# A change to a kernel

A Trainium2 kernel in raw Bass. Each change is traced through the code before it is run; then its result is given, and at the end why.

## The inputs

From the reference program:

~~~python
kernel_name = 'mk_seq_preln_d4_jaxref_r8_49b393'
~~~

The reference program's inputs, by name, type and shape:

~~~text
L0_attn_x: float32 [2, 512, 256]
L0_attn_Wq: float32 [256, 2048]
L0_attn_bq: float32 [2048]
L0_attn_Wk: float32 [256, 2048]
L0_attn_bk: float32 [2048]
L0_attn_Wv: float32 [256, 2048]
L0_attn_bv: float32 [2048]
L0_attn_Wo: float32 [2048, 256]
L0_attn_bo: float32 [256]
L0_ffn_router: float32 [256, 8]
L0_ffn_w_up_gate: float32 [8, 256, 352]
L0_ffn_w_down: float32 [8, 176, 256]
L0_ffn_shared_w_up_gate: float32 [256, 1408]
L0_ffn_shared_w_down: float32 [704, 256]
L1_attn_ln1_w: float32 [256]
L1_attn_ln1_b: float32 [256]
L1_attn_ln2_w: float32 [256]
L1_attn_ln2_b: float32 [256]
L1_attn_time_decay: float32 [256]
L1_attn_time_first: float32 [256]
L1_attn_tmk: float32 [256]
L1_attn_tmv: float32 [256]
L1_attn_tmr: float32 [256]
L1_attn_Wk: float32 [256, 256]
L1_attn_Wv: float32 [256, 256]
L1_attn_Wr: float32 [256, 256]
L1_attn_Wo: float32 [256, 256]
L1_attn_cmk: float32 [256]
L1_attn_cmr: float32 [256]
L1_attn_Wck: float32 [1024, 256]
L1_attn_Wcv: float32 [256, 1024]
L1_attn_Wcr: float32 [256, 256]
L1_ffn_wg: float32 [256, 8]
L1_ffn_fc1_w: float32 [8, 256, 1024]
L1_ffn_fc1_b: float32 [8, 1024]
L1_ffn_fc2_w: float32 [8, 1024, 256]
L1_ffn_fc2_b: float32 [8, 256]
L2_attn_norm_w: float32 [256]
L2_attn_in_proj_w: float32 [1024, 256]
L2_attn_conv_w: float32 [512, 1, 4]
L2_attn_conv_b: float32 [512]
L2_attn_x_proj_w: float32 [33, 512]
L2_attn_dt_w: float32 [512, 1]
L2_attn_dt_b: float32 [512]
L2_attn_A_log: float32 [512, 16]
L2_attn_D_param: float32 [512]
L2_attn_out_proj_w: float32 [256, 512]
L2_ffn_w_gate_up: float32 [2048, 256]
L2_ffn_w_proj: float32 [256, 1024]
L3_attn_wq: float32 [256, 256]
L3_attn_wk: float32 [256, 64]
L3_attn_wv: float32 [256, 64]
L3_attn_wo: float32 [256, 256]
L3_ffn_Wr: float32 [16, 256]
L3_ffn_bias: float32 [16]
L3_ffn_Wg: float32 [16, 256, 128]
L3_ffn_Wu: float32 [16, 256, 128]
L3_ffn_Wd: float32 [16, 128, 256]
L3_ffn_sWg: float32 [256, 128]
L3_ffn_sWu: float32 [256, 128]
L3_ffn_sWd: float32 [128, 256]
~~~

## The kernel

This version passes the check below. Parts that the changes do not touch are left out, as marked.

~~~python
from contextlib import ExitStack
import concourse.bass as bass
from concourse import mybir
import numpy as np
F32 = mybir.dt.float32
F32R = mybir.dt.float32r
BF16 = mybir.dt.bfloat16
U32 = mybir.dt.uint32
ALU = mybir.AluOpType
ACT = mybir.ActivationFunctionType
AX = mybir.AxisListType
P = 128
BATCH, SEQ, DM = 2, 512, 256
TOK = BATCH * SEQ
TT = TOK // P
KT = DM // P
ST = SEQ // P
# ... lines 18 to 30 left out
    def step(self, ins):
        ins.then_inc(self.sem, 1)
        self.n = self.n + 1
    def sync(self):
        self.eng.wait_ge(self.sem, self.n)
def build(nc, t, out):
    ctx = ExitStack()
    with ctx:
        def sb(name, shape, dt=F32):
            return fixed.take(name, shape, dt)
        def sem(name):
            return ctx.enter_context(nc.semaphore(name))
        psum = ctx.enter_context(nc.psum_tensor("psum", [P, 8, 512], F32))
        bank = [psum[:, i, :] for i in range(8)]
        class Region:
            def __init__(self, start, size):
                self.start, self.at, self.end = start, start, start + size
            def take(self, name, shape, dt=F32):
                here = self.at
                self.at += (int(np.prod(shape[1:])) * mybir.dt.size(dt) + 31) // 32 * 32
                assert self.at <= self.end, (name, self.at - self.start)
                return nc.alloc_sbuf_tensor_at(name, shape, dt, offset=here)
            def fresh(self):
                return Region(self.start, self.end - self.start)
# ... lines 55 to 57 left out
        w_odd = Region(w_even.end, 52 * 1024 + 128)
        work = Region(w_odd.end, nc.sbuf_usable_end - w_odd.end)
        def early(n, least):
            return isinstance(n, int) and n < least
        ident = sb("ident", [P, P])
# ... lines 63 to 72 left out
        before = sb("before", [P, P], BF16)
# ... lines 74 to 78 left out
        xnT = sb("xnT", [P, KT, TOK])
# ... lines 80 to 88 left out
        s_cols_mm = sem("columns_turned")
        s_cols = sem("columns_ready")
# ... lines 91 to 93 left out
        s_turn = sem("ln_feature_tile_turned")
        s_xT0 = sem("ln_feature_tile0_ready")
        s_xT1 = sem("ln_feature_tile1_ready")
        s_out = sem("output_stored")
# ... lines 98 to 123 left out
        s_exp = sem("a0_exp_done")
        s_inv = sem("a0_reciprocal_ready")
        s_prob = sem("a0_prob_ready")
        s_pT_mm = sem("a0_prob_turned")
        s_pT0, s_pT1 = sem("a0_probT_s0_ready"), sem("a0_probT_rest_ready")
        s_o_mm = sem("a0_pv_product")
# ... lines 130 to 136 stand in the diff
        TERMS = [(k, *parts) for k in range(KT) for parts in PARTS]
        routings = Count()
        routing_sems = [sem("router_loaded"), sem("router_product"), sem("logit_difference_ready"), sem("logit_exp_ready"),
                        sem("choice_ready"), sem("positions_product"), sem("weights_of_tokens_ready")]
        s_g_high, s_g_low = sem("gated_weights_high_ready"), sem("gated_weights_low_ready")
        s_xhi = sem("x_high_ready")
        s_xlo = sem("x_low_ready")
        s_hT_low = sem("gated_hiddenT_low_ready")
        def to_split(g):
            pieces = [(g.gu[:, k], g.gu_parts[0][:, k], g.gu_parts[1][:, k]) for k in range(KT)]
            for c, r in enumerate(g.rows):
                n = g.pairs + (g.single if c == 0 else 0)
                pieces.append((g.dn[0:r, 0:n, c], g.dn_parts[0][0:r, 0:n, c], g.dn_parts[1][0:r, 0:n, c]))
            return pieces
        gated_sems = [sem("gated_weights_loaded"), sem("gated_gate_up_product"), sem("gated_silu_ready"),
                      sem("gated_hidden_ready"), sem("gated_hidden_turned"), sem("gated_hiddenT_ready"),
                      sem("gated_half_product"), sem("gated_half_added")]
        def routing(g, w, wo_, ranks):
            name, routed, g.ranks = g.name, g.routed, ranks
            g.router = wo_.take(f"{name}_router", [P, KT, routed])
            g.logits = w.take(f"{name}_logits", [P, TT, routed])
            g.top = w.take(f"{name}_top", [P, TT, 8])
            g.top_at = w.take(f"{name}_top_at", [P, TT, 8], U32)
            g.top_f = w.take(f"{name}_top_f", [P, TT, 2])
            g.first = w.take(f"{name}_first", [P, TT, routed])
            g.second = w.take(f"{name}_second", [P, TT, routed])
            g.chosen = w.take(f"{name}_chosen", [P, 2, ranks * TT, routed], BF16)
            g.weight = w.take(f"{name}_weight", [P, TT, g.experts])
            g.tmp = [w.take(f"{name}_tmp{i}", [P, TT, routed]) for i in range(3)]
            g.small = [w.take(f"{name}_small{i}", [P, TT]) for i in range(5)]
            g.s_router, g.s_logits, g.s_diff, g.s_exp, g.s_chosen, g.s_count, g.s_weight = routing_sems
            g.turn = routings.next() + 1
        def gated(name, routed, shared, hidden, wo_, before_=None):
            g = Gated()
            g.name, g.routed, g.experts, g.hidden = name, routed, routed + shared, hidden
            g.pairs, g.single = g.experts // 2, g.experts % 2
            g.rows = [min(P, 2 * hidden - c) for c in range(0, 2 * hidden, P)]
            w = work.fresh()
            def parted(what, shape):
                at = wo_.at
                return (wo_.take(f"{name}_{what}", shape), w.take(f"{name}_{what}_high", shape, F32R),
                        nc.alloc_sbuf_tensor_at(f"{name}_{what}_low", shape, F32R, offset=at))
            g.gu, *g.gu_parts = parted("gate_up", [P, KT, g.experts, 2 * hidden])
            g.dn, *g.dn_parts = parted("down", [P, g.pairs + g.single, len(g.rows), DM])
            g.x_parts = [w.take(f"{name}_x_{c}", [P, KT, TOK], F32R) for c in ("high", "low")]
            routing(g, w, wo_, 1)
            g.silu = [w.take(f"{name}_silu{i}", [P, 2, hidden]) for i in range(2)]
            g.h = [w.take(f"{name}_h{i}", [P, len(g.rows) * P]) for i in range(2)]
            g.hT_parts = [[w.take(f"{name}_hT_{c}{i}", [P, len(g.rows) * P], F32R) for i in range(2)] for c in ("high", "low")]
            g.s_w, g.s_gu, g.s_silu, g.s_h, g.s_turn, g.s_hT, g.s_acc, g.s_res = gated_sems
            g.steps0 = 2 * (before_.pairs + before_.single) * ST if before_ else 0
            g.half0 = 2 if before_ else 0
            g.pieces0 = len(to_split(before_)) if before_ else 0
            g.loads = 27 if before_ else 12
            return g
        ffn0 = gated("f0", 8, 4, 176, w_odd.fresh())
# ... lines 193 to 244 left out
        s_w1 = sem("stage_weights_loaded")
        LOADED = {"m1": 16 * 7, "m2": 16 * 12, "a3": 16 * 16, "f3_router": 16 * 18}
# ... lines 247 to 269 left out
        ex.name, ex.routed, ex.experts = "f1", EXPERTS1, EXPERTS1
        w, wo_ = work.fresh(), w_odd.fresh()
# ... lines 272 to 290 left out
        share = w.take("f1_share", [P, 2, TT])
# ... lines 292 to 308 left out
        s_cleared = sem("f1_slot_rows_cleared_or_m2_c_rows_stored")
# ... lines 310 to 322 left out
        STATE, TAPS = 16, 4
# ... lines 324 to 475 left out
        for c, (tile_, b) in enumerate(((0, 0), (None, 0), (0, 1), (None, 1), (1, 0), (1, 1))):
            toks = slice(b * SEQ, (b + 1) * SEQ)
            if tile_ is None:
                QK3.append(((k_high3[:, toks], k_low3[:, toks]), 4 + c % 4, 1.0))
            else:
                QK3.append(((q_high3[:, tile_, toks], q_low3[:, tile_, toks]), 4 + c % 4, SCALE3))
# ... lines 482 to 491 stand in the diff
                for v in range(2):
                    step(v, v, 0)
                start = 1
            with eng.Fori(start, STATE * (half + 1) // 2) as i:
                for v in range(2):
                    step(2 * i + v, v, i)
        def walk(eng, g, step, end):
            for half in range(2):
                for j in range(ST):
                    step(half, 0, j)
                with eng.Fori(1, g.pairs) as q:
                    for j in range(ST):
                        step(half, q, j)
                if g.single:
# ... lines 506 to 511 left out
        def _(sp):
# ... lines 513 to 539 left out
            sp.dma_start(g.router[:], t["L0_ffn_router"].rearrange("(k p) e -> p k e", p=P)).then_inc(g.s_router, 16)
            for k in range(KT):
                sp.dma_start(g.gu[:, k, 0:8, :], t["L0_ffn_w_up_gate"].rearrange("e (k p) m -> k p e m", p=P)[k]).then_inc(g.s_w, 16)
# ... lines 543 to 578 left out
            sp.wait_ge(s_res, ADDED["m1"])
            sp.wait_ge(s_zeros, 1)
            sp.dma_start(slot_rows.rearrange("(p s) d -> p s d", p=P), taken[:, 0, 0:1, :].broadcast_to([P, 2 * TT, DM])
                         ).then_inc(s_cleared, 16)
            load_ternary(0)
            sp.dma_start(fc2_b[:], t["L1_ffn_fc2_b"].rearrange("(a e) d -> a e d", a=1).broadcast_to([P, EXPERTS1, DM])).then_inc(s_rows_b, 16)
# ... lines 585 to 591 left out
            for e in range(EXPERTS1):
# ... lines 593 to 604 left out
                elif e == 6:
                    sp.dma_start(in_raw[:], rows("L2_attn_in_proj_w")).then_inc(s_w1, 16)
                    sp.dma_start(out_raw[:], rows("L2_attn_out_proj_w")).then_inc(s_w1, 16)
                    sp.dma_start(xp_raw[:], t["L2_attn_x_proj_w"]).then_inc(s_w1, 16)
                    sp.dma_start(A_raw[:], rows("L2_attn_A_log")).then_inc(s_w1, 16)
                    sp.dma_start(conv_w[:], t["L2_attn_conv_w"].rearrange("(m p) a c -> p m (a c)", p=P)).then_inc(s_w1, 16)
            sp.wait_ge(s_bc, 1)
            sp.dma_start(c_rows, bc_f[STATE:2 * STATE, :]).then_inc(s_cleared, 16)
            sp.wait_ge(s_cleared, 32)
            for N in range(2 * STATE):
                if N >= 2:
                    sp.wait_ge(s_hc, 2 * N - 2)
                n = N % STATE
                sp.dma_start(c_wide[N % 2][:], c_rows[n:n + 1, :].broadcast_to([P, TOK])).then_inc(s_cw[N % 2], 16)
            sp.wait_ge(s_wt, len(turns1) + len(turns2) + len(turns6))
# ... lines 620 to 626 stand in the diff
                    for e in (0, 8):
                        loads3.append((g.gu[:, k, e:e + 8, c * P:(c + 1) * P], src[:, e:e + 8], g.s_w))
                    src = t["L3_ffn_" + shared].rearrange("(k p) m -> k p m", p=P)[k]
                    loads3.append((g.gu[:, k, 16, c * P:(c + 1) * P], src, g.s_w))
            for q in (0, 4):
                src = t["L3_ffn_Wd"].rearrange("(q c) p d -> p q c d", c=2)
                loads3.append((g.dn[:, q:q + 4, :, :], src[:, q:q + 4], g.s_w))
            loads3.append((g.dn[:, 8, 0, :], t["L3_ffn_sWd"], g.s_w))
            def stack(n):
                g, b, u = n // BATCH, n % BATCH, n % STACKS3
                toks = slice(b * SEQ, (b + 1) * SEQ)
                high, low = (part[32 * (g % 4):32 * (g % 4) + 32, g // 4, toks].bitcast(F32) for part in (q_high3, q_low3))
                for c, src in enumerate((high, low, high)):
                    sp.dma_start(q_stack3[u][32 * c:32 * c + 32, :].bitcast(F32), src).then_inc(s_stack3[u], 16)
                for c, part in enumerate((k_high3, k_high3, k_low3)):
# ... lines 642 to 646 left out
            for n in range(UNITS3):
# ... lines 648 to 652 left out
                    sp.wait_ge(s_low3, 6)
                if n >= STACKS3:
                    sp.wait_ge(s_scT3, NJ3 * (n + 1 - STACKS3))
                stack(n)
# ... lines 657 to 665 stand in the diff
            ch.step(pool.memset(ident[:], 0.0))
            ch.step(pool.memset(mask_bf[:], 0.0))
            ch.step(pool.memset(maskT_bf[:], 0.0))
            ch.sync()
            ch.step(pool.affine_select(ident[:], ident[:], pattern=[[-1, P]], base=0, channel_multiplier=1,
# ... lines 671 to 676 left out
            ch.step(pool.tensor_copy(ident_bf[:], ident[:]))
# ... lines 678 to 691 left out
            def put_tokens():
                pool.wait_ge(s_cleared, 16)
                pool.wait_ge(s_norm, TT * 6)
                pool.wait_ge(ex.s_weight, ex.turn)
# ... lines 696 to 724 left out
            def spread_and_states():
# ... lines 726 to 729 left out
                for c in range(3):
                    ins = pool.affine_select(select[:], select[:], pattern=[[-1, 2 * STATE], [0, P]], base=-2 * STATE * c,
# ... lines 732 to 735 left out
                ins.then_inc(s_const, 1)
# ... lines 737 to 747 left out
            def clear_stacks():
# ... lines 749 to 754 left out
                for c in range(2):
                    for u in range(STACKS3):
                        rows = k_stack3[u][96:128]
                        ins = pool.affine_select(rows, rows.bitcast(F32), pattern=[[-1, REP3], [0, SEQ]], base=-REP3 * c,
# ... lines 759 to 761 left out
                        else:
                            ins.then_inc(s_clear3, 1)
                    ch.sync()
                pool.wait_ge(s_clear3, STACKS3)
            def clear_v():
                pool.wait_ge(s_res, ADDED["f2"])
# ... lines 768 to 770 left out
            def low_parts(g):
                for n, (value, high, low) in enumerate(to_split(g)):
                    pool.wait_ge(s_g_high, g.pieces0 + n + 1)
                    pool.tensor_tensor(low, value, high.bitcast(F32), ALU.subtract).then_inc(s_g_low, 1)
            pool.wait_ge(s_const, 1)
            ln_rstd(0)
            for n in range(1, LNS):
# ... lines 778 to 785 stand in the diff
                if n == 7:
                    spread_and_states()
                if n == 8:
                    clear_stacks()
# ... lines 790 to 800 left out
        def _(pe):
            def ln_turn(n, src, m=None):
                for b in range(BATCH):
                    for k in range(KT):
# ... lines 805 to 809 left out
                        mm.then_inc(s_turn, 1)
            pe.wait_ge(s_const, 1)
            pe.wait_ge(s_rows, 16 * 5)
            pe.transpose(bank[7][:, 0:112], rows_a[:], ident[0:112, 0:112]).then_inc(s_cols_mm, 1)
# ... lines 814 to 904 left out
            def open_sums(c):
                pe.matmul(bank[c], ones_bf[0:1, :], zero_row[:], start=True, stop=True)
            def route(g, n, bias=None):
                pe.wait_ge(s_xT0, 2 * n + 2)
                pe.wait_ge(s_xT1, 2 * n + 2)
                pe.wait_ge(g.s_router, 16 * g.turn)
                for j in range(TT):
                    if bias is not None:
                        pe.matmul(bank[7][:, j * g.routed:(j + 1) * g.routed], ones_row[:], bias[:], start=True, stop=False)
                    for k in range(KT):
                        mm = pe.matmul(bank[7][:, j * g.routed:(j + 1) * g.routed], xnT[:, k, j * P:(j + 1) * P],
                                       g.router[:, k, :], start=(k == 0 and bias is None), stop=(k == KT - 1))
                mm.then_inc(g.s_logits, 1)
            def count_before(g):
                n = g.ranks * TT * g.routed
                pe.wait_ge(g.s_chosen, g.turn)
# ... lines 921 to 926 stand in the diff
                pe.wait_ge(s_g_low, g.pieces0 + KT)
                pe.wait_ge(s_xlo, 6 if g.half0 else 1)
                def at(half, q, j, back):
                    if j >= back:
# ... lines 931 to 934 left out
                def chunks(q):
                    return [(0, g.hidden)] if g.single and isinstance(q, int) and q == g.pairs else list(enumerate(g.rows))
                def gate_up(half, q, j, s):
                    pe.wait_ge(g.s_h, s - 1) if not (isinstance(s, int) and s < 2) else None
                    e_n = 1 if isinstance(q, int) and q == g.pairs else 2
                    for e in range(e_n):
                        for n, (k, x_, w_) in enumerate(TERMS):
# ... lines 942 to 946 left out
                def turn(half, q, j, s):
# ... lines 948 to 950 left out
                    mm.then_inc(g.s_turn, 1)
                def down(half, q, j, s):
                    pe.wait_ge(g.s_hT, s + 1)
                    pe.wait_ge(s_hT_low, s + 1)
# ... lines 955 to 965 left out
                def step(half, q, j):
                    stage(gate_up, half, q, j, 0)
                    stage(turn, half, q, j, 1)
                    stage(down, half, q, j, 2)
                for half in range(2):
                    if half:
                        pe.wait_ge(g.s_res, 2 * g.half0 + 2)
                    for c in (6, 7):
                        open_sums(c)
                    pe.wait_ge(s_g_low, g.pieces0 + len(to_split(g)))
# ... lines 976 to 1087 left out
            def state_space2():
# ... lines 1089 to 1124 left out
                def add_state(N, c):
                    pe.wait_ge(s_hc, 2 * N + c + 1)
                    for b in range(BATCH):
                        mm = pe.matmul(bank[2 * c + b], ident[:], hc2[c][:, b, :], start=False, stop=True,
                                       skip_group_check=True)
# ... lines 1130 to 1190 left out
            def attention3():
# ... lines 1192 to 1238 left out
                def turned_scores(n, i):
# ... lines 1240 to 1248 left out
                    for h, j in enumerate(heads):
                        pe.matmul(o[:, h], k_stack3[u][:, j, s0:s0 + P], q_stack3[u][:, s0:], start=(h == 0), stop=False,
                                  skip_group_check=True)
                    pe.matmul(o[:, :, 0:P], ident_bf[:], maskT_bf[:].unsqueeze(1).broadcast_to([P, len(heads), P]),
                              start=False, stop=True, skip_group_check=True).then_inc(s_scT3, 1)
                def attend(n, s):
# ... lines 1255 to 1261 left out
                    for j in range(REP3):
# ... lines 1263 to 1265 left out
                        mm = pe.matmul(bank[6][32 * j:32 * j + 32, s * P:], v_all3[:, b * ST + s, g, :],
                                       probT3[n % 2][:, at:at + wide], start=(s == 0), stop=(s == ST - 1), tile_position=(0, 32 * j),
                                       skip_group_check=True)
# ... lines 1269 to 1301 left out
                for b in range(BATCH):
                    for k in range(KT):
                        for j in range(ST):
                            mm = pe.transpose(bank[2 * b + k][:, j * P:(j + 1) * P], o3[:, b * ST + j, k * P:(k + 1) * P], ident[:])
# ... lines 1306 to 1308 left out
            def experts3():
                g = ffn3
                pe.wait_ge(s_res, ADDED["a3"])
                pe.wait_ge(s_w1, LOADED["f3_router"])
                for k in range(KT):
# ... lines 1314 to 1322 stand in the diff
            count_before(ffn0)
            gated_layer(ffn0)
            recurrence1()
            ln_turn(5, xn)
            route(ex, 2)
# ... lines 1328 to 1332 left out
            experts3()
        @block.scalar
        def _(act):
            def ln_copy(m):
                for b in range(BATCH):
                    act.wait_ge(s_turn, KT * BATCH * m + KT * b + 1)
                    act.copy(xnT[:, 0, b * SEQ:(b + 1) * SEQ], bank[2 * b][:]).then_inc(s_xT0, 1)
            ln_copy(0)
            with act.Fori(0, HEADS0 // 2) as i:
                for u in range(2):
                    for b in range(BATCH):
                        n = 4 * i + 2 * u + b
                        act.wait_ge(s_v_mm, n + 1)
                        act.copy(v0[:, b], bank[2][:].rearrange("p (j d) -> p j d", j=ST)).then_inc(s_v, 1)
                        for r, j in enumerate((3, 2, 0, 1)):
                            if j != 0:
                                act.wait_ge(s_nmax, 3 * n + min(r, 2) + 1)
                            act.activation(prob[:, T_AT[j]:T_AT[j] + (j + 1) * P],
                                           bank[3 + T_AT[j] // 512][:, T_AT[j] % 512:T_AT[j] % 512 + (j + 1) * P],
                                           ACT.Exp, bias=nmax[:, j:j + 1], accum_out=rsum[:, j:j + 1]).then_inc(s_exp, 1)
                        act.wait_ge(s_pT_mm, 3 * n + 1)
                        act.copy(probT[:, 0:512], bank[0][:]).then_inc(s_pT0, 1)
            def high_parts(g, m):
                act.wait_ge(g.s_w, 16 * g.loads)
                if g.half0:
                    act.wait_ge(s_oT3_mm, 4)
                else:
                    act.wait_ge(s_wo_mm, 4)
                for value, high, low in to_split(g):
                    act.copy(high, value).then_inc(s_g_high, 1)
                ln_copy(m)
                plain = 2 * (6 if g.half0 else 2)
                act.wait_ge(s_xT0, plain)
                act.wait_ge(s_xT1, plain)
                act.copy(g.x_parts[0][:], xnT[:]).then_inc(s_xhi, 1)
            def gated_layer(g):
                steps = (g.pairs + g.single) * ST
                def step(half, q, j):
                    s = g.steps0 + half * steps + q * ST + j
                    e_n = 1 if isinstance(q, int) and q == g.pairs else 2
                    act.wait_ge(g.s_gu, s + 1)
                    act.activation(g.silu[j % 2][:, 0:e_n, :], psum[:, 2 * (j % 2):2 * (j % 2) + e_n, 0:g.hidden],
                                   ACT.Silu).then_inc(g.s_silu, 1)
                    if not (isinstance(q, int) and q == 0 and j == 0):
                        turned(s - 1, (j + 1) % 2, g.pairs if isinstance(q, int) and q == g.pairs and j > 0 else None)
                def turned(s, odd, q=None):
                    n = P if q is not None and g.single else len(g.rows) * P
                    act.wait_ge(g.s_turn, s + 1)
                    act.copy(g.hT_parts[0][odd][:, 0:n], bank[4 + odd][:, 0:n]).then_inc(g.s_hT, 1)
                walk(act, g, step, lambda half: turned(g.steps0 + (half + 1) * steps - 1, 1, g.pairs))
# ... lines 1383 to 1393 left out
            def shifted(m, wname, bname):
                for b in range(BATCH):
                    act.wait_ge(s_turn, KT * BATCH * m + KT * b + 1)
                    act.activation(xp[:, 0, b, 1:], bank[2 * b], ACT.Identity, scale=col_b(wname, 0),
                                   bias=col_b(bname, 0)).then_inc(s_xp[0], 1)
# ... lines 1399 to 1425 left out
            def experts1():
# ... lines 1427 to 1432 left out
                def gelu(e):
                    if e >= 2:
                        act.wait_ge(s_eo_mm, e - 1)
                    for c in range(4):
                        act.wait_ge(s_fc1_mm, 4 * e + c + 1)
                        for m in range(2):
                            at = FC1B + MT * e + 2 * c + m
                            ins = act.activation(hid1[e % 2][:, 2 * c + m, :], bank[5 + c % 2][:, m * CAP1:(m + 1) * CAP1], ACT.Gelu,
                                                 bias=cols_a[:, at:at + 1])
# ... lines 1442 to 1447 left out
            def state_space2():
# ... lines 1449 to 1469 left out
                for half in range(2):
# ... lines 1471 to 1477 left out
                    for c in range(2):
                        act.wait_ge(s_z_mm, 2 * half + c + 1)
                        act.activation(sz2[:, c].rearrange("p (b s) -> p b s", b=BATCH), psum[:, 4 + 2 * c:6 + 2 * c, :],
                                       ACT.Silu).then_inc(s_sz, 1)
            def attention3():
# ... lines 1483 to 1494 left out
                for n in range(UNITS3 + 2):
                    if 2 <= n:
# ... lines 1497 to 1499 left out
                        act.copy(pvT3[:], bank[6]).then_inc(s_pvT3, 1)
# ... lines 1501 to 1503 left out
                for c in range(4):
                    act.wait_ge(s_oT3_mm, c + 1)
                    act.copy(o3T[:, c % 2, (c // 2) * SEQ:(c // 2 + 1) * SEQ], bank[c]).then_inc(s_oT3, 1)
            def ternary2():
                copy_turned(turns6)
                for b in range(BATCH):
                    for k in range(KT):
                        act.wait_ge(s_turn, KT * BATCH * 6 + KT * b + k + 1)
                        act.copy(x_hi[:, k, b * SEQ:(b + 1) * SEQ], bank[2 * b + k]).then_inc(s_xhi, 1)
                for n in range(BATCH * MT):
# ... lines 1514 to 1517 left out
                    act.activation(silu6[i][:], bank[4 + 2 * i], ACT.Silu).then_inc(s_silu6, 1)
# ... lines 1519 to 1522 left out
                    act.copy(h_hi[i][:], h6[i][:]).then_inc(s_hhi, 1)
                    act.activation(sq6[i][:], h6[i][:], ACT.Square).then_inc(s_sq6, 1)
            recurrence1()
            experts1()
# ... lines 1527 to 1536 stand in the diff
            def ln_stats(src, j):
                ch.step(dve.bn_stats(stats[:, j, :], src[:, j, :]))
            def layernorm(n, src, dst, done=None, first=1, per=1):
                for j in range(TT):
                    if done is not None and j % 2 == 0:
# ... lines 1542 to 1544 left out
            def normalise(n, src, dst):
# ... lines 1546 to 1551 left out
                for j in range(TT):
                    dve.tensor_scalar(dst[:, j, :], src[:, j, :], meanvar[:, j, 0:1], rstd[:, j:j + 1],
                                      ALU.subtract, ALU.mult).then_inc(s_norm, 1)
            def ln_copy(m):
                for b in range(BATCH):
                    dve.wait_ge(s_turn, KT * BATCH * m + KT * b + 2)
                    dve.tensor_copy(xnT[:, 1, b * SEQ:(b + 1) * SEQ], bank[2 * b + 1][:]).then_inc(s_xT1, 1)
            dve.wait_ge(s_x, 16)
            layernorm(0, x, xn)
            dve.wait_ge(s_cols_mm, 1)
            dve.tensor_copy(cols_a[:], bank[7][:, 0:112]).then_inc(s_cols, 1)
            ln_copy(0)
            dve.wait_ge(s_cols, 1)
# ... lines 1565 to 1572 left out
            def heads(i, last=False):
                for u in range(2):
                    for b in range(BATCH):
                        n = 4 * i + 2 * u + b
                        for r, j in enumerate((3, 2, 0, 1)):
# ... lines 1578 to 1580 left out
                            ins = dve.tensor_reduce(nmax[:, j:j + 1], o, AX.X, ALU.max, negate=True)
                            if j != 2:
                                ins.then_inc(s_nmax, 1)
                        if not (last and u == 1 and b == 1):
                            keys(2 * i + (2 * u + b + 1) // 2, n + 1, (b + 1) % 2)
                        dve.wait_ge(s_exp, 4 * n + 4)
                        dve.reciprocal(rinv[:], rsum[:]).then_inc(s_inv, 1)
                        dve.wait_ge(s_inv, n + 1)
                        for r, j in enumerate((3, 2, 0, 1)):
                            o = prob[:, T_AT[j]:T_AT[j] + (j + 1) * P]
                            ins = dve.tensor_scalar(o, o, rinv[:, j:j + 1], None, ALU.mult)
# ... lines 1592 to 1612 left out
            def add_residual(n):
                for c in range(4):
                    o = x[:, 2 * c:2 * c + 2, :]
                    dve.wait_ge(s_wo_mm, c + 1)
                    dve.tensor_tensor(o, o, bank[c][:].rearrange("p (j d) -> p j d", j=2), ALU.add).then_inc(s_res, 1)
            add_residual(0)
            def pick_two(g):
                for j in range(TT):
                    ch.step(dve.max(g.top[:, j, :], g.logits[:, j, :]))
                ch.sync()
                for j in range(TT):
                    ch.step(dve.max_index(g.top_at[:, j, :], g.top[:, j, :], g.logits[:, j, :]))
                ch.sync()
                ch.step(dve.tensor_copy(g.top_f[:], g.top_at[:, :, 0:2]))
                ch.sync()
                no = expert_no[:, 0:g.routed].unsqueeze(1).broadcast_to([P, TT, g.routed])
                for c, o in enumerate((g.first, g.second)):
                    ch.step(dve.tensor_tensor(o[:], no, g.top_f[:, :, c:c + 1].broadcast_to([P, TT, g.routed]), ALU.is_equal))
                ch.sync()
            def wide(small, g):
                return small[:].unsqueeze(2).broadcast_to([P, TT, g.routed])
            def choose(g, positions=True):
                dve.wait_ge(g.s_logits, g.turn)
# ... lines 1636 to 1638 left out
                dve.tensor_tensor(g.small[0][:], g.top[:, :, 1], g.top[:, :, 0], ALU.subtract).then_inc(g.s_diff, 1)
                if positions:
# ... lines 1641 to 1648 left out
                    for e in range(g.routed):
                        ins = dve.tensor_tensor_scan(g.chosen[:, 1, 1:, e], ones_bf[:, 0:n - 1], g.chosen[:, 0, 0:n - 1, e], 0.0,
                                                     ALU.mult, ALU.add)
                        if e < g.routed - 1:
# ... lines 1653 to 1658 stand in the diff
                ch.step(dve.reciprocal(g.small[3][:], g.small[2][:]))
                ch.sync()
                ch.step(dve.tensor_tensor(g.small[4][:], g.small[1][:], g.small[3][:], ALU.mult))
                ch.step(dve.tensor_tensor(g.tmp[0][:], g.first[:], wide(g.small[3], g), ALU.mult))
# ... lines 1663 to 1670 stand in the diff
            def clear(g):
                for i in range(2):
                    ch.step(dve.memset(g.h[i][:], 0.0))
                ch.step(dve.memset(g.weight[:, :, g.routed:], 1.0))
                ch.sync()
            g = ffn0
            layernorm(1, x, xn, s_res)
            ln_copy(1)
            low_x(g)
            choose(g)
            clear(g)
            dve.wait_ge(g.s_count, g.turn)
            dve.scalar_tensor_tensor(g.weight[:, :, 0:g.routed], bank[7][:, 0:TT * g.routed].rearrange("p (j e) -> p j e", j=TT),
                                     float(CAP0), g.tmp[2][:], ALU.is_lt, ALU.mult).then_inc(g.s_weight, 1)
            dve.wait_ge(g.s_weight, g.turn)
            def gated_layer(g):
                steps = (g.pairs + g.single) * ST
                def step(half, q, j):
                    s = g.steps0 + half * steps + q * ST + j
                    e_n = 1 if isinstance(q, int) and q == g.pairs else 2
                    dve.wait_ge(g.s_silu, s + 1)
                    for e in range(e_n):
                        ins = dve.scalar_tensor_tensor(
                            g.h[j % 2][:, e * g.hidden:(e + 1) * g.hidden], g.silu[j % 2][:, e, :],
                            g.weight[:, half * ST + j, bass.ds(2 * q + e, 1)],
                            bank[2 * (j % 2) + e][:, g.hidden:2 * g.hidden], ALU.mult, ALU.mult)
                    ins.then_inc(g.s_h, 1)
                    if not (isinstance(q, int) and q == 0 and j == 0):
                        low(s - 1, (j + 1) % 2, g.pairs if isinstance(q, int) and q == g.pairs and j > 0 else None)
                def low(s, odd, q=None):
                    n = P if q is not None and g.single else len(g.rows) * P
                    dve.wait_ge(g.s_hT, s + 1)
                    dve.tensor_tensor(g.hT_parts[1][odd][:, 0:n], bank[4 + odd][:, 0:n], g.hT_parts[0][odd][:, 0:n].bitcast(F32),
                                      ALU.subtract).then_inc(s_hT_low, 1)
                def end(half):
                    low(g.steps0 + (half + 1) * steps - 1, 1, g.pairs)
                    dve.wait_ge(g.s_acc, g.half0 + half + 1)
                    for c in range(2):
                        o = x[:, half * ST + 2 * c:half * ST + 2 * c + 2, :]
                        dve.tensor_tensor(o, o, bank[6 + c].rearrange("p (j d) -> p j d", j=2), ALU.add).then_inc(g.s_res, 1)
                walk(dve, g, step, end)
            gated_layer(ffn0)
            def shifted(m, wname, bname):
                for b in range(BATCH):
                    dve.wait_ge(s_turn, KT * BATCH * m + KT * b + 2)
# ... lines 1716 to 1798 left out
            def experts1():
# ... lines 1800 to 1866 left out
                for c in range(4):
                    dve.wait_ge(s_taken[c], 16 * 4)
                    for r in range(2):
                        for j in (2 * c, 2 * c + 1):
                            ins = dve.scalar_tensor_tensor(x[:, j, :], taken[:, r, j, :], share[:, r, j:j + 1], x[:, j, :], ALU.mult, ALU.add)
# ... lines 1872 to 1880 left out
            def state_space2():
# ... lines 1882 to 1911 left out
                for c in range(CT2):
# ... lines 1913 to 1915 left out
                    for j in range(1, TAPS):
                        ch.sync()
                        ins = dve.scalar_tensor_tensor(o, xi2[c % 2][:, :, j:j + SEQ], conv_w[:, c, j:j + 1], o, ALU.mult, ALU.add)
# ... lines 1919 to 1935 left out
                def state(N, v, i):
                    for c in range(2):
# ... lines 1938 to 1944 left out
                        for b in range(BATCH):
                            ins = dve.tensor_tensor_scan(h2[c][:, b], dec2[c][:, b], bank[4 + 2 * c + b], 0.0, ALU.mult, ALU.add)
# ... lines 1947 to 1985 left out
            def ternary2():
# ... lines 1987 to 2006 left out
                for j in range(TT):
                    ins = dve.scalar_tensor_tensor(x[:, j, :], bank[j // 2][:, (j % 2) * DM:(j % 2 + 1) * DM], inv6[:, j:j + 1],
# ... lines 2009 to 2012 left out
            def attention3():
# ... lines 2014 to 2033 left out
                def max_rows(n):
                    m, parts, pieces = max3[n % 2], max_parts3[n % 2], max_of3[n % 2]
# ... lines 2036 to 2042 left out
                    dve.tensor_tensor(parts[:, :, REP3:], m[:], parts[:, :, 0:REP3].bitcast(F32), ALU.subtract).then_inc(s_mparts3, 1)
# ... lines 2044 to 2067 left out
                for c in range(4):
                    o = x[:, 2 * c:2 * c + 2, :]
                    dve.wait_ge(s_wo3_mm, c + 1)
                    dve.tensor_tensor(o, o, bank[4 + c].rearrange("p (j d) -> p j d", j=2), ALU.add).then_inc(s_res, 1)
            def experts3():
                g = ffn3
# ... lines 2074 to 2086 stand in the diff
    'L0_attn_x', 'L0_attn_Wq', 'L0_attn_bq', 'L0_attn_Wk',
    'L0_attn_bk', 'L0_attn_Wv', 'L0_attn_bv', 'L0_attn_Wo',
    'L0_attn_bo', 'L0_ffn_router', 'L0_ffn_w_up_gate', 'L0_ffn_w_down',
    'L0_ffn_shared_w_up_gate', 'L0_ffn_shared_w_down', 'L1_attn_ln1_w', 'L1_attn_ln1_b',
# ... lines 2091 to 2099 left out
    'L3_attn_wo', 'L3_ffn_Wr', 'L3_ffn_bias', 'L3_ffn_Wg',
# ... lines 2101 to 2120 left out
~~~

## The check

Each version is built for the chip and then run in the instruction-level simulator with its race detector on. The run must end, and the outputs must be finite and agree with the reference within bounds. A version can fail by a data race, a semaphore race, a deadlock, NaN or inf, wrong values, a read of memory that it has not written, or a refusal by the build. The simulator fills memory that was never written with NaN and refuses most reads of bytes that still belong to an earlier tile.

## Change 1, to the kernel above

~~~diff
--- before.py
+++ after.py
@@ -130,7 +130,7 @@
         s_o = sem("a0_oT_ready")
         s_wo_mm = sem("a0_out_product")
         s_res = sem("residual_added")
-        ADDED = {"a0": 4, "m1": 8, "f1": 12, "m2": 16, "f2": 20, "a3": 24}
+        ADDED = {"a0": 4, "m1": 8, "f1": 12, "m2": 16, "f2": 20, "a3": 24, "f3": 28}
         class Gated:
             pass
         PARTS = ((0, 0), (1, 0), (0, 1))
@@ -482,10 +482,37 @@
         s_oT3_mm = sem("a3_out_turned")
         s_oT3 = sem("a3_outT_ready")
         s_wo3_mm = sem("a3_out_product")
-        ffn3 = gated("f3", 16, 1, 128, w_odd.fresh(), ffn0)
+        class Wide:
+            pass
+        TERMS_W = [(k, *parts) for k in range(KT) for parts in ((0, 0), (0, 1), (1, 0))]
+        s_wh, s_wl, s_wgu, s_wsilu, s_wh_mul, s_wdown = s_g_high, s_g_low, gated_sems[1], gated_sems[2], gated_sems[3], gated_sems[4]
+        WB = 3
+        s_wb = [gated_sems[5], gated_sems[6], s_hT_low]
+        ffn3 = Wide()
+        EXPERTS3, HID3 = 16, 128
+        w, wo_ = work.fresh(), w_odd.fresh()
+        ffn3.gu = wo_.take("f3_gate_up", [P, KT, EXPERTS3 + 1, 2 * HID3])
+        ffn3.dn = wo_.take("f3_down", [P, EXPERTS3 // 2 + 1, 2, DM])
+        ffn3.s_w, ffn3.loads = gated_sems[0], 12 + 15
+        ffn3.x = [w.take(f"f3_x_{c}", [P, KT, TOK], F32R) for c in ("high", "low")]
+        ffn3.w = [[w.take(f"f3_w_{c}{u}", [P, KT, 2 * HID3], F32R) for u in range(2)] for c in ("high", "low")]
+        ffn3.silu = [w.take(f"f3_silu{u}", [P, SEQ]) for u in range(2)]
+        ffn3.h = [w.take(f"f3_h{u}", [P, SEQ]) for u in range(2)]
+        ffn3.share = [w.take(f"f3_share{u}", [P, SEQ]) for u in range(WB)]
+        steps0 = 2 * (ffn0.pairs + ffn0.single) * ST
+        ffn3.high0 = len(to_split(ffn0))
+        ffn3.step0 = steps0
+        ffn3.share0 = [steps0, 2, steps0]
+        ffn3.steps = [(EXPERTS3, b, None) for b in range(BATCH)]
+        ffn3.steps += [(e, b, b * EXPERTS3 + e) for b in range(BATCH) for e in range(EXPERTS3)]
+        ffn3.name, ffn3.routed, ffn3.experts = "f3", EXPERTS3, EXPERTS3
+        routing(ffn3, w, w, 1)
+        logitsT = w.take("f3_logitsT", [EXPERTS3, TOK])
+        shareT = w.take("f3_shareT", [EXPERTS3, TOK])
+        share_rows = nc.dram_tensor("f3_share_rows", (EXPERTS3, TOK), F32, kind="Internal").ap()
         w = Region((work.end - 4096) // 32 * 32, 4096)
         wr_raw = w.take("f3_router_raw", [16, DM])
-        bias_row = w.take("f3_bias", [1, 16])
+        bias_col = w.take("f3_bias", [EXPERTS3, 1])
         def states(eng, half, step):
             start = STATE * half // 2
             if half == 0:
@@ -620,7 +647,7 @@
             for dst, name in ((wq3, "wq"), (wk3, "wk"), (wv3, "wv"), (wo3, "wo")):
                 sp.dma_start(dst[:], rows("L3_attn_" + name)).then_inc(s_w1, 16)
             g = ffn3
-            loads3 = [(wr_raw[:], t["L3_ffn_Wr"], s_w1), (bias_row[:], t["L3_ffn_bias"].rearrange("(a c) -> a c", a=1), s_w1)]
+            loads3 = [(wr_raw[:], t["L3_ffn_Wr"], s_w1), (bias_col[:], t["L3_ffn_bias"].rearrange("(a c) -> a c", c=1), s_w1)]
             for k in range(KT):
                 for c, (name, shared) in enumerate((("Wg", "sWg"), ("Wu", "sWu"))):
                     src = t["L3_ffn_" + name].rearrange("e (k p) m -> k p e m", p=P)[k]
@@ -657,9 +684,20 @@
                 if n >= 2:
                     for dst, src, loaded in loads3[2 * (n - 2):2 * (n - 1)]:
                         sp.dma_start(dst, src).then_inc(loaded, 16)
-            sp.wait_ge(ffn3.s_res, 8)
-            sp.dma_start(out.rearrange("b (j p) d -> p (b j) d", p=P), x[:]).then_inc(s_out, 16)
-            sp.wait_ge(s_out, 16)
+            sp.wait_ge(s_cols, 3 + BATCH)
+            sp.dma_start(share_rows, shareT[:]).then_inc(s_cleared, 16)
+            sp.wait_ge(s_cleared, 48)
+            g = ffn3
+            for s, (e, b, m) in enumerate(g.steps):
+                if m is not None:
+                    if m >= WB:
+                        sp.wait_ge(s_wh_mul, g.step0 + s - WB + 1)
+                    sp.dma_start(g.share[m % WB][:], share_rows[e:e + 1, b * SEQ:(b + 1) * SEQ].broadcast_to([P, SEQ])
+                                 ).then_inc(s_wb[m % WB], 16)
+            for c in range(4):
+                sp.wait_ge(s_res, ADDED["f3"] - 3 + c)
+                sp.dma_start(out.rearrange("b (j p) d -> p (b j) d", p=P)[:, 2 * c:2 * c + 2], x[:, 2 * c:2 * c + 2]).then_inc(s_out, 16)
+            sp.wait_ge(s_out, 64)
         @block.gpsimd
         def _(pool):
             ch = Chain(pool, s_pool)
@@ -778,8 +816,6 @@
                 ln_rstd(n)
                 if n == 1:
                     low_parts(ffn0)
-                if n == 10:
-                    low_parts(ffn3)
                 if n == 5:
                     put_tokens()
                     take_outputs()
@@ -921,6 +957,23 @@
                 pe.matmul(bank[7][:, 0:n], before[:], g.chosen[:, 0].rearrange("p j e -> p (j e)"), start=True, stop=False)
                 pe.matmul(bank[7][:, 0:n], ones_bf[:], g.chosen[:, 1].rearrange("p j e -> p (j e)"),
                           start=False, stop=True).then_inc(g.s_count, 1)
+            def wide_up(g, s):
+                e, b, _ = g.steps[s]
+                pe.wait_ge(s_wl, g.high0 + s + 1)
+                if s >= 2:
+                    pe.wait_ge(s_wh_mul, g.step0 + s - 1)
+                for c in range(2):
+                    for n, (k, w_, x_) in enumerate(TERMS_W):
+                        mm = pe.matmul(bank[4 + 2 * (s % 2) + c], g.w[w_][s % 2][:, k, c * P:(c + 1) * P],
+                                       g.x[x_][:, k, b * SEQ:(b + 1) * SEQ], start=(n == 0), stop=(n == len(TERMS_W) - 1))
+                mm.then_inc(s_wgu, 1)
+            def wide_down(g, s):
+                e, b, _ = g.steps[s]
+                pe.wait_ge(s_wh_mul, g.step0 + s + 1)
+                for j in range(ST):
+                    mm = pe.matmul(bank[2 * b + j // 2][:, (j % 2) * DM:(j % 2 + 1) * DM], g.h[s % 2][:, j * P:(j + 1) * P],
+                                   g.dn[:, e // 2, e % 2, :], start=False, stop=True, skip_group_check=True)
+                mm.then_inc(s_wdown, 1)
             def gated_layer(g):
                 steps = (g.pairs + g.single) * ST
                 pe.wait_ge(g.s_weight, g.turn)
@@ -1314,9 +1367,39 @@
                     mm = pe.transpose(bank[7][:, k * 16:(k + 1) * 16], wr_raw[:, k * P:(k + 1) * P], ident[0:16, 0:16])
                 mm.then_inc(s_cols_mm, 1)
                 ln_turn(10, xn)
-                route(g, 5, bias_row)
-                pe.wait_ge(g.s_w, 16 * (12 + 15))
-                gated_layer(g)
+                pe.wait_ge(s_xT0, 12)
+                pe.wait_ge(s_xT1, 12)
+                pe.wait_ge(g.s_router, 16 * g.turn)
+                for b in range(BATCH):
+                    for k in range(KT):
+                        mm = pe.matmul(bank[6 + b][0:EXPERTS3], g.router[:, k, :], xnT[:, k, b * SEQ:(b + 1) * SEQ],
+                                       start=(k == 0), stop=(k == KT - 1))
+                mm.then_inc(g.s_logits, 1)
+                pe.wait_ge(s_xhi, 9)
+                pe.wait_ge(s_xlo, 9)
+                wide_up(g, 0)
+                pe.wait_ge(s_cols, 2 + BATCH)
+                for j in range(TT):
+                    mm = pe.transpose(bank[3][:, j * EXPERTS3:(j + 1) * EXPERTS3], logitsT[:, j * P:(j + 1) * P],
+                                      ident[0:EXPERTS3, 0:EXPERTS3])
+                mm.then_inc(g.s_count, 1)
+                wide_up(g, 1)
+                for c in range(2):
+                    open_sums(c)
+                wide_down(g, 0)
+                wide_up(g, 2)
+                pe.wait_ge(g.s_weight, g.turn)
+                for j in range(TT):
+                    mm = pe.transpose(bank[2 + j // ST][0:EXPERTS3, (j % ST) * P:(j % ST + 1) * P], g.tmp[2][:, j, :], ident[:])
+                mm.then_inc(s_cols_mm, 1)
+                pe.wait_ge(s_cols, 3 + BATCH)
+                for c in range(2, 4):
+                    open_sums(c)
+                wide_down(g, 1)
+                for s in range(3, len(g.steps)):
+                    wide_up(g, s)
+                    wide_down(g, s - 1)
+                wide_down(g, len(g.steps) - 1)
             ln_turn(1, xn)
             pe.wait_ge(ffn0.s_w, 16 * 12)
             route(ffn0, 1)
@@ -1527,10 +1610,40 @@
             state_space2()
             ternary2()
             attention3()
-            high_parts(ffn3, 8)
-            act.wait_ge(ffn3.s_diff, ffn3.turn)
-            act.activation(ffn3.small[1][:], ffn3.small[0][:], ACT.Exp).then_inc(ffn3.s_exp, 1)
-            gated_layer(ffn3)
+            def wide_high(g, s):
+                if s >= 2:
+                    act.wait_ge(s_wgu, g.step0 + s - 1)
+                act.copy(g.w[0][s % 2][:], g.gu[:, :, g.steps[s][0], :]).then_inc(s_wh, 1)
+            def wide_silu(g, s):
+                act.wait_ge(s_wgu, g.step0 + s + 1)
+                if s >= 2:
+                    act.wait_ge(s_wh_mul, g.step0 + s - 1)
+                act.activation(g.silu[s % 2][:], bank[4 + 2 * (s % 2)], ACT.Silu).then_inc(s_wsilu, 1)
+            def experts3():
+                g = ffn3
+                act.wait_ge(s_res, ADDED["a3"])
+                act.wait_ge(g.s_w, 16 * g.loads)
+                wide_high(g, 0)
+                for b in range(BATCH):
+                    o = slice(b * SEQ, (b + 1) * SEQ)
+                    for k in range(KT):
+                        act.wait_ge(s_turn, KT * BATCH * 8 + KT * b + k + 1)
+                        if k == 0:
+                            act.copy(xnT[:, 0, o], bank[2 * b]).then_inc(s_xT0, 1)
+                        act.copy(g.x[0][:, k, o], bank[2 * b + k]).then_inc(s_xhi, 1)
+                wide_high(g, 1)
+                act.wait_ge(s_w1, LOADED["f3_router"])
+                act.wait_ge(g.s_logits, g.turn)
+                for b in range(BATCH):
+                    act.activation(logitsT[:, b * SEQ:(b + 1) * SEQ], bank[6 + b][0:EXPERTS3], ACT.Identity, bias=bias_col[:]).then_inc(s_cols, 1)
+                for s in range(len(g.steps)):
+                    wide_silu(g, s)
+                    if s + 2 < len(g.steps):
+                        wide_high(g, s + 2)
+                    if s == 0:
+                        act.wait_ge(g.s_diff, g.turn)
+                        act.activation(g.small[1][:], g.small[0][:], ACT.Exp).then_inc(g.s_exp, 1)
+            experts3()
         @block.vector
         def _(dve):
             ch = Chain(dve, s_vec)
@@ -1653,6 +1766,9 @@
                             ch.step(ins)
                     ch.sync()
                     ins.then_inc(g.s_chosen, 1)
+                shares(g)
+                ch.sync()
+            def shares(g):
                 dve.wait_ge(g.s_exp, g.turn)
                 ch.step(dve.tensor_scalar(g.small[2][:], g.small[1][:], 1.0, None, ALU.add))
                 ch.sync()
@@ -1663,8 +1779,26 @@
                 ch.sync()
                 ch.step(dve.tensor_tensor(g.tmp[1][:], g.second[:], wide(g.small[4], g), ALU.mult))
                 ch.sync()
-                ch.step(dve.tensor_tensor(g.tmp[2][:], g.tmp[0][:], g.tmp[1][:], ALU.add))
-                ch.sync()
+                ins = dve.tensor_tensor(g.tmp[2][:], g.tmp[0][:], g.tmp[1][:], ALU.add)
+                if g is ffn3:
+                    ins.then_inc(g.s_weight, 1)
+                else:
+                    ch.step(ins)
+            def wide_low(g, s):
+                dve.wait_ge(s_wh, g.high0 + s + 1)
+                dve.tensor_tensor(g.w[1][s % 2][:], g.gu[:, :, g.steps[s][0], :], g.w[0][s % 2][:].bitcast(F32), ALU.subtract).then_inc(s_wl, 1)
+            def wide_mul(g, s):
+                e, b, m = g.steps[s]
+                dve.wait_ge(s_wsilu, g.step0 + s + 1)
+                if s >= 2:
+                    dve.wait_ge(s_wdown, g.step0 + s - 1)
+                ins = dve.tensor_tensor(g.h[s % 2][:], g.silu[s % 2][:], bank[5 + 2 * (s % 2)], ALU.mult)
+                if m is not None:
+                    ch.step(ins)
+                    ch.sync()
+                    dve.wait_ge(s_wb[m % WB], g.share0[m % WB] + 16 * (m // WB) + 16)
+                    ins = dve.tensor_tensor(g.h[s % 2][:], g.h[s % 2][:], g.share[m % WB][:], ALU.mult)
+                ins.then_inc(s_wh_mul, 1)
             def low_x(g):
                 dve.wait_ge(s_xhi, 6 if g.half0 else 1)
                 dve.tensor_tensor(g.x_parts[1][:], xnT[:], g.x_parts[0][:].bitcast(F32), ALU.subtract).then_inc(s_xlo, 1)
@@ -2074,13 +2208,34 @@
                 dve.wait_ge(s_cols_mm, 4)
                 dve.tensor_copy(g.router[:], bank[7][:, 0:32].rearrange("p (k e) -> p k e", k=KT)).then_inc(g.s_router, 16)
                 layernorm(10, x, xn, s_res, ADDED["f2"] + 1)
-                ln_copy(8)
-                low_x(g)
-                choose(g, positions=False)
-                clear(g)
-                dve.tensor_copy(g.weight[:, :, 0:g.routed], g.tmp[2][:]).then_inc(g.s_weight, 1)
-                dve.wait_ge(g.s_weight, g.turn)
-                gated_layer(g)
+                wide_low(g, 0)
+                for b in range(BATCH):
+                    o = slice(b * SEQ, (b + 1) * SEQ)
+                    for k in range(KT):
+                        if k == 0:
+                            dve.wait_ge(s_turn, KT * BATCH * 8 + KT * b + 2)
+                            dve.tensor_copy(xnT[:, 1, o], bank[2 * b + 1]).then_inc(s_xT1, 1)
+                        dve.wait_ge(s_xhi, 4 + KT * b + k + 2)
+                        dve.tensor_tensor(g.x[1][:, k, o], bank[2 * b + k], g.x[0][:, k, o].bitcast(F32), ALU.subtract).then_inc(s_xlo, 1)
+                wide_low(g, 1)
+                dve.wait_ge(g.s_count, g.turn)
+                ch.step(dve.tensor_copy(g.logits[:], bank[3][:, 0:TT * g.routed].rearrange("p (j e) -> p j e", j=TT)))
+                ch.sync()
+                pick_two(g)
+                dve.tensor_tensor(g.small[0][:], g.top[:, :, 1], g.top[:, :, 0], ALU.subtract).then_inc(g.s_diff, 1)
+                wide_mul(g, 0)
+                wide_low(g, 2)
+                shares(g)
+                dve.wait_ge(s_cols_mm, 5)
+                dve.tensor_copy(shareT[:].rearrange("p (b s) -> p b s", b=BATCH), psum[0:EXPERTS3, 2:4, :]).then_inc(s_cols, 1)
+                for s in range(1, len(g.steps)):
+                    wide_mul(g, s)
+                    if s + 2 < len(g.steps):
+                        wide_low(g, s + 2)
+                for c in range(4):
+                    dve.wait_ge(s_wdown, g.step0 + len(g.steps) - (1 if c < 2 else 0))
+                    o = x[:, 2 * c:2 * c + 2, :]
+                    dve.tensor_tensor(o, o, bank[c].rearrange("p (j d) -> p j d", j=2), ALU.add).then_inc(s_res, 1)
             attention3()
             experts3()
 _INS = [
~~~

### Trace

1. Hunks in order.
 - `ADDED` gains `"f3": 28`.
 - ffn3 becomes `Wide`: `gu`, `dn` in w_odd; `x`, `w`, `silu`, `h`, `share`, routing tiles, `logitsT`, `shareT` in work; DRAM `share_rows`; reused semaphores `s_wh` to `s_wb`; `bias_col` [16,1].
 - SP: bias load, `share_rows` store, 32 broadcast loads on three semaphores, output in four pieces.
 - Pool: `low_parts(ffn3)` removed.
 - PE: `wide_up` (banks 4 to 7), `wide_down` (banks 0 to 3), logits in banks 6 and 7, transposes in banks 3 and 2/3.
 - ACT: `wide_high`, `wide_silu`, new `experts3` reading banks 0 to 3.
 - DVE: `shares` split from `choose`, `wide_low`, `wide_mul`, new `experts3`.

2. Space. w_odd: `gu` is 2·17·256·4 = 34816 bytes and `dn` is 9·2·256·4 = 18432 bytes; the sum is 53248 against 52·1024+128 = 53376. It fits. In work: x 16384, w 8192, silu 4096, h 4096, share 6144, logitsT and shareT 8192, routing about 5 KiB, near 51 KiB. The removed version held a 34816-byte high copy of gate/up, 18432 of down and 16384 of x there, so the region shrinks and stays clear of the last 4096 bytes.

3. Semaphore bases. ffn0 has 6 pairs, no single: 2·6·4 = 48 steps. `gated_sems[1..4]` stand at 48, `gated_sems[5]` and `s_hT_low` at 48, and `gated_sems[6]` (`s_acc`, one per half) at 2. `share0 = [48, 2, 48]` agrees. `s_wh` and `s_wl` stand at `len(to_split(ffn0))`, which is `high0`. The Trainium skill asks for a DMA semaphore that is dedicated and zero at its first DMA use; these are not, but each wait names base + 16·(m//3) + 16, and the load for m+3 is issued only after `s_wh_mul` shows step s-3 finished. No two loads on one semaphore are in flight together. The counts close.

4. `s_xhi`: 1 from ffn0, 4 from ternary2, then 4 more gives 9. DVE waits `4 + KT*b + k + 2`, that is 6, 7, 8, 9. The old `s_xlo` wait of 6 implies base 5, so 9 is right. `s_cols`: ACT adds 2 and DVE one, with waits 2+BATCH = 4 and 5. They need base 2; one increment of cols_a is printed, the other lies in omitted lines. The DVE increment follows `s_cols_mm >= 5`, which PE raises after its wait of 4, so the two sources are ordered. `s_cleared` goes 32 to 48.

5. Double buffers. `wide_high(s)` waits 48+s-1, so product s-2 is done, and PE had waited for its low part, so DVE no longer reads that `g.w[0]` slot. `wide_silu(s)` waits for mul s-2. `wide_mul(s)` waits for down s-2 before overwriting `h`. For s=2, m=0: wait 48+16 = 64 on `s_wb[0]`. For s=5, m=3: SP waits `s_wh_mul` at 51, so step 2 has read share slot 0. Last s=33, m=31: slot 1, wait 2+160+16 = 178; m=1,4,...,31 is 11 loads, 2+176 = 178. This closes.

6. Could the mixed prologue deadlock? PE does up 0, waits logitsT from ACT, does the logits turns, up 1, down 0. ACT does silu 0 and high 2, then waits `s_diff`, which DVE raises before mul 0. DVE mul 0 needs silu 0, already issued before ACT's wait. `shares` needs the Exp, issued after it. PE up 2 needs low 2, which DVE does before `shares`. PE then waits `s_weight`, turns tmp[2], and DVE copies shareT. SP stores it and loads the shares. No cycle.

7. PE banks. Logits in 6/7: router bytes in bank 7 were copied before `s_router`; up 1 overwrites 6/7 only after `s_cols >= 4`. Bank 3 is rewritten after `s_xhi` and `s_xlo` 9, and turned shares wait `s_weight`, after the logits copy. `open_sums(2)` and `(3)` wait `s_cols` 5. In the steady loop ACT reads bank 4+2(s%2) and DVE bank 5+2(s%2), so they differ. The final adds: steps 2 to 17 are b=0, so banks 0/1 are complete with 33 downs. These close.

8. Banks 0 to 3 during the copy of turned x. ACT, for each b, k: `act.wait_ge(s_turn, KT * BATCH * 8 + KT * b + k + 1)` then `act.copy(g.x[0][:, k, o], bank[2 * b + k])`. DVE, at k=0: `dve.wait_ge(s_turn, KT * BATCH * 8 + KT * b + 2)` then `dve.tensor_copy(xnT[:, 1, o], bank[2 * b + 1])`. Can both read bank 2b+1 at once? For b=0: ACT's k=1 copy waits s_turn 34 and reads bank 1; DVE's copy waits s_turn 34 and reads bank 1. Neither waits for the other: ACT waits on nothing from DVE here after the turn, and DVE's `s_xhi` wait comes after its copy. The same holds for b=1, bank 3, at 36.

9. Does time separate them? ACT first makes two 512-column copies of bank 0, (172+512)/1.2 = 570 ns each by the skill's table. DVE first finishes `normalise` and then `wide_low(g, 0)`, 512 columns, before its 632-cycle (658 ns) copy. If both begin together, ACT reaches bank 1 near 1140 ns while DVE holds it from about 590 to 1250 ns. Overlap is plausible and nothing excludes it.

10. Does a read against a read count? The Trainium skill's PSUM page says ScalarE and VectorE reads of one bank and quadrant at the same time raise `PSUM_COLLISION` and return wrong data, disjoint columns included. The old ffn3 code kept the engines apart: ACT read banks 0 and 2, DVE banks 1 and 3, and the high part came from xnT in SBUF. Attention 0 also makes ACT's j=2 exp wait for a later reduce (`min(r, 2) + 1`). The new direct read removes the separation.

11. Remaining places. bank 2b against DVE's low part: DVE waits `s_xhi` 6 or 8, after both ACT copies. The output pieces wait 25 to 28 on `s_res`, matching four adds. `shares` for ffn0 still steps and syncs before `g.tmp[2]` is used. Operand placement is legal: at most one PSUM tensor input per DVE instruction.

12. Weighing. Counts, space, slots and queue order close. What remains is the unordered pair on banks 1 and 3, ACT's high copy against DVE's xnT copy. It is harmless to values in a plain model but a PSUM bank conflict by the hardware rule. Whether the detector reports it depends on its treatment of two reads, so the forecast is a bank conflict with moderate confidence.

Verdict before the run: it fails with a data race (chance of passing: 42 in 100).

### Result

The version failed with a data race.

~~~text
PsumBankConflict: PSUM bank conflict (core 0): Activation READ(psum) and the earlier DVE READ(psum) both use PSUM bank 1, partitions 0-31, and nothing orders them: the earlier instruction is DVE instruction #1772 and engine Activation is only synchronized with DVE instructions through #1766.
Prior Instruction I-10379 : DVE TensorCopy wait:S[ln_feature_tile_turned]>=34 out=[dt.float32@xnT_65_set+1024:[[2048, 128], [1, 512]]] in=[dt.float32@psum_set+512:[[4096, 128], [1, 512]]]  update:S[ln_feature_tile1_ready]++1
Current Instruction I-7697 : ACT TensorCopy wait:S[ln_feature_tile_turned]>=34 out=[dt.float32r@f3_x_high_282_set+1024:[[2048, 128], [1, 512]]] in=[dt.float32@psum_set+512:[[4096, 128], [1, 512]]]  update:S[x_high_ready]++1
~~~

## Trying a fix

Step 8 of the trace found this fault. DVE instruction #1772 (I-10379) is the copy of bank 1 into `xnT`; ACT's I-7697 is the k=1 copy into `f3_x_high`. Both wait only for `s_turn` 34, and ACT is synchronized with DVE only through #1766.

~~~diff
--- before.py
+++ after.py
@@ -1631,4 +1631,6 @@
                         if k == 0:
                             act.copy(xnT[:, 0, o], bank[2 * b]).then_inc(s_xT0, 1)
+                        else:
+                            act.wait_ge(s_xT1, 11 + b)
                         act.copy(g.x[0][:, k, o], bank[2 * b + k]).then_inc(s_xhi, 1)
                 wide_high(g, 1)
~~~

PE's wait for `s_xT1` 12 implies base 10, so 11 and 12 mark DVE's copies of banks 1 and 3. ACT then reads each bank after DVE, and DVE's low parts already follow `s_xhi`. No cycle arises: before each copy DVE needs only the turns and earlier ACT work. DVE's second increment follows its first. The risk is a base set in left-out lines, or a later fault in the new expert loop; the printed counts there close. Chance of passing: 82 in 100.

The patched version passed the check.

The patched version passed, so the run confirms an order for the pairs on banks 1 and 3; it was not run on a chip. The patch cures the fault with one wait that serves both values of `b`. ACT keeps its direct PSUM read and gives up only the freedom to make its k=1 copy before or beside DVE's copy. Base 10 was inferred from PE's printed wait for 12; the increments before it lie partly in left-out lines.

## Why change 1 failed

The rule comes from the message and from the Trainium skill's PSUM page: two engines may not access one bank and quadrant together, reads included. A wait on PE's turns orders each reader after PE, and neither reader against the other.

In the passing kernel the DVE copy stood in `ln_copy`, while ACT's `ln_copy` read only banks 0 and 2, and ACT made the high part from `xnT` in SBUF.

A chip is exposed too when the copies overlap in time. The skill reports `PSUM_COLLISION` and mostly wrong data for ScalarE-read with VectorE-read. Whether they overlap here is not run.

The trace in hindsight. The verdict before the run was right. Step 8 decided it, and step 10 supplied the read-against-read rule; both hold. Step 4's base of 2 for `s_cols` rests on left-out lines. Step 9's timing overlap is an estimate that the result does not test, since the checker asks only for an order. The result settles step 12's doubt: the detector does report two unordered reads of one bank. The trace named no second fault, and the patched version showed none.

To carry over. When a change makes one engine read PSUM directly instead of an SBUF copy, list each bank and 32-partition quadrant that ScalarE and VectorE both touch and find the wait that orders them, even where both only read; two waits on the same PE semaphore value order neither against the other.
